# A change to a kernel

A Trainium2 kernel in raw Bass. Each change is traced through the code before it is run; then its result is given, and at the end why.

## The inputs

The reference program's inputs, by name, type and shape:

~~~text
x: float32 [32, 128, 512]
ctx_512: float32 [32, 128, 128]
g_xattn: float32 [1]
g_ffn: float32 [1]
L0_ffn_Wg1: float32 [8, 512]
L0_ffn_Wg2: float32 [8, 8]
L0_ffn_Wup: float32 [8, 256, 512]
L0_ffn_bup: float32 [8, 256]
L0_ffn_Wdown: float32 [8, 512, 256]
L0_ffn_bdown: float32 [8, 512]
~~~

## The kernel

This version passes the check below. Parts that the changes do not touch are left out, as marked.

~~~python
import concourse.bass as bass
from concourse import mybir
from contextlib import ExitStack
F32 = mybir.dt.float32
F32R = mybir.dt.float32r
BF16 = mybir.dt.bfloat16
I32 = mybir.dt.int32
U32 = mybir.dt.uint32
ALU = mybir.AluOpType
ACT = mybir.ActivationFunctionType
X_AXIS = mybir.AxisListType.X
P = 128
B, S, D = 32, 128, 512
KV, G, HD = 8, 4, 16
H = KV * G
E, HE = 8, 256
DC, HC = D // P, HE // P
PARTS = 6
QROWS = PARTS * HD
MROWS = 3
MHALF = KV // 2 * (G + 1)
MWIDE = 68
KQ = P + G * P
REGION = B * S + P
TILES = 2 * B * S // P + E - 1
ROWS = E * REGION
WCHUNK = 512
WCOLS = E * (DC * HE + HC * D)
DOWN0 = E * DC * HE
EPS = 1e-5
O_LOAD, O_NORM, O_QT, O_S, O_ST, O_OUT, O_GATE, O_ROUTE, O_SLOT = range(9)
STEPS = B + O_SLOT
LOOP0 = 12
MIXLAG = 4
MIXRING = 8
TURN_DVE = (0, 2, 4)
RING = 4
def valid(b, n=B):
    return not isinstance(b, int) or 0 <= b < n
def turned(k, b):
    on_dve = k in TURN_DVE
    mine = [j for j in range(KV) if (j in TURN_DVE) == on_dve]
    return on_dve, b * len(mine) + mine.index(k) + 1
def wait(eng, sem, value):
    if not isinstance(value, int) or value > 0:
        eng.wait_ge(sem, value)
def pipeline(eng, step, steps, first, last, unroll):
    for s in range(first):
        step(s, s % unroll)
    with eng.Fori(0, (last - first) // unroll) as i:
        for u in range(unroll):
            step(i * unroll + (first + u), (first + u) % unroll)
    for s in range(last, steps):
        step(s, s % unroll)
def tile_pipeline(eng, step):
    first, unroll = 8, 8
    last = first + (TILES - first) // unroll * unroll
    for s in range(first):
        step(s, s % unroll, s == 0)
    with eng.Fori(0, (last - first) // unroll) as i:
        for u in range(unroll):
            step(i * unroll + (first + u), u, u == 0)
    for s in range(last, TILES + 4):
        step(s, s % unroll, s == last)
def block_kernel(nc, x_d, ctx_d, gx_d, gf_d, wg1_d, wg2_d, w_d, bup_d, bdn_d, out_d):
    slots_d = nc.dram_tensor("slots", (ROWS, D), F32, kind="Internal").ap()
    y_d = nc.dram_tensor("expert_out", (TILES * P, D), F32, kind="Internal").ap()
    x2_d = nc.dram_tensor("x2_scratch", (B, S, D), F32, kind="Internal").ap()
    top = ExitStack()
    with top:
        def sb(name, shape, dt, stack=top):
            return stack.enter_context(nc.sbuf_tensor(name, shape, dt))
        def sem(name):
            return top.enter_context(nc.semaphore(name))
# ... lines 75 to 99 left out
        probs = sb("probs", [P, KV * G * S], F32, p1)
        o_sb = sb("o_sb", [P, G * S], F32, p1)
        x_res = [sb(f"x_res{i}", [P, D], F32, p1) for i in range(2)]
        z_t = sb("z_t", [P, D], F32, p1)
        nmax = [sb(f"nmax{i}", [P, H], F32, p1) for i in range(2)]
        nm_rem = sb("nm_rem", [P, H // 2], F32, p1)
        nm_parts = [sb(f"nm_parts{i}", [P, MWIDE], BF16, p1) for i in range(2)]
        mt_sb = [sb(f"mt_sb{i}", [MROWS * MHALF, S], BF16, p1) for i in range(2)]
        ident_b = sb("ident_b", [P, P], BF16, p1)
        before = sb("before", [P, P], BF16, p1)
        ones_b = sb("ones_b", [P, P], BF16, p1)
        wg1 = sb("wg1", [P, DC * E], F32, p1)
        wg2 = sb("wg2", [E, E], F32, p1)
        st_n = sb("st_n", [P, 6], F32, p1)
        mv_n = sb("mv_n", [P, 2], F32, p1)
        ve_n = sb("ve_n", [P, 1], F32, p1)
        rs_n = sb("rs_n", [P, 1], F32, p1)
        st_o = sb("st_o", [P, 6], F32, p1)
        mv_o = sb("mv_o", [P, 2], F32, p1)
        ve_o = sb("ve_o", [P, 1], F32, p1)
        rs_o = sb("rs_o", [P, 1], F32, p1)
        minus_half = sb("minus_half", [P, 1], F32, p1)
        eps = sb("eps", [P, 1], F32, p1)
        rden = sb("rden", [P, G * 4], F32, p1)
        th_sb = sb("th_sb", [E, S], F32, p1)
        lg_sb = [sb(f"lg_sb{i}", [P, E], F32, p1) for i in range(2)]
        top8 = sb("top8", [P, E], F32, p1)
        idx8 = sb("idx8", [P, E], U32, p1)
        idxf = sb("idxf", [P, 2], F32, p1)
        m1 = [sb(f"m1_{i}", [P, E], F32, p1) for i in range(2)]
        m2 = [sb(f"m2_{i}", [P, E], F32, p1) for i in range(2)]
        m12 = [sb(f"m12_{i}", [P, E], BF16, p1) for i in range(2)]
        pos = sb("pos", [P, E], F32, p1)
        junk = sb("junk", [P, 3 * E], F32, p1)
        slot_f = sb("slot_f", [P, 2], F32, p1)
        p1.close()
        p23 = ExitStack()
        r_in = [sb(f"r_in{i}", [P, D], F32, p23) for i in range(MIXRING)]
        coef = [sb(f"coef{i}", [P, B], F32, p23) for i in range(2)]
        rows_all = sb("rows_all", [P, 2 * B], I32, p23)
        p2 = ExitStack()
        bup = sb("bup", [P, E * HE], F32, p2)
        bdn = sb("bdn", [P, E * D], F32, p2)
        z_s = [sb(f"z_s{i}", [P, D], F32, p2) for i in range(RING)]
        zh = [sb(f"zh{i}", [P, D], F32R, p2) for i in range(2)]
        zl = [sb(f"zl{i}", [P, D], F32R, p2) for i in range(2)]
        u_sb = [sb(f"u_sb{i}", [P, HE], F32, p2) for i in range(2)]
        t_sb = [sb(f"t_sb{i}", [P, HE], F32, p2) for i in range(2)]
        h_sb = [sb(f"h_sb{i}", [P, HE], F32, p2) for i in range(2)]
        hh = [sb(f"hh{i}", [P, HE], F32R, p2) for i in range(2)]
        hl = [sb(f"hl{i}", [P, HE], F32R, p2) for i in range(2)]
        y_sb = [sb(f"y_sb{i}", [P, D], F32, p2) for i in range(2)]
        zeros = y_sb[1]
        count = sb("count", [P, E], F32, p2)
        ntile = sb("ntile", [P, E], F32, p2)
        tend = sb("tend", [P, E], F32, p2)
        tskip = sb("tskip", [P, E], F32, p2)
        past = sb("past", [P, TILES * E], F32, p2)
        pastw = sb("pastw", [P, TILES * E], F32, p2)
        tile_e = sb("tile_e", [P, TILES], F32, p2)
        tile_r = sb("tile_r", [P, TILES], F32, p2)
        tab_e = sb("tab_e", [P, TILES], I32, p2)
        tab_r = sb("tab_r", [P, TILES], I32, p2)
        upto = sb("upto", [P, E * E], F32, p2)
        upton = sb("upton", [P, E * E], F32, p2)
        live = sb("live", [P, TILES], F32, p2)
        row_f = sb("row_f", [P, TILES], F32, p2)
        pad_i = sb("pad_i", [P, E], I32, p2)
        drop = sb("drop", [P, E], F32, p2)
        shift = sb("shift", [P, 2 * B], F32, p2)
        egap = sb("egap", [P, B], F32, p2)
        sden = sb("sden", [P, B], F32, p2)
        p2.close()
        p23.close()
        p12.close()
        p3 = ExitStack()
        r_late = sb("r_late", [P, (B - MIXRING) * D], F32, p3)
        g_idx = [sb(f"g_idx{i}", [P, 2], I32, p3) for i in range(MIXRING)]
        y1 = [sb(f"y1_{i}", [P, D], F32, p3) for i in range(MIXRING)]
        y2 = [sb(f"y2_{i}", [P, D], F32, p3) for i in range(MIXRING)]
        p3.close()
        bank = [top.enter_context(nc.psum_tensor(f"bank{i}", [P, 512], F32)) for i in range(8)]
        s_ps, st_ps, qt_ps, bank_a, bank_b = bank[0:2], bank[2:4], bank[4:6], bank[6], bank[7]
        const_ready = sem("const_ready")
        const_dma = sem("const_dma")
        gate_ready = sem("gate_ready")
        x_loaded = [sem(f"x_loaded{i}") for i in range(2)]
        c_loaded = [sem(f"c_loaded{i}") for i in range(2)]
        res_loaded = [sem(f"res_loaded{i}") for i in range(2)]
        w_loaded = sem("w_loaded")
        w_hi_done, w_lo_done = sem("w_hi_done"), sem("w_lo_done")
        n_stats, n_mv, n_ve, n_rs, n_done = (sem(f"n_{n}") for n in ("stats", "mv", "ve", "rs", "done"))
        q_hi, q_rem, q_mid, q_lo = (sem(f"q_{n}") for n in ("hi", "rem", "mid", "lo"))
        k_hi, k_rem_done, k_mid, k_lo, v_done = (sem(n) for n in ("k_hi", "k_rem_done", "k_mid", "k_lo", "v_done"))
        qt_done, qt_act, qt_dve = sem("qt_done"), sem("qt_act"), sem("qt_dve")
        s_done, max_done = sem("s_done"), sem("max_done")
        nm_hi, nm_remd, nm_mid, nm_lo = (sem(f"nm_{n}") for n in ("hi", "remd", "mid", "lo"))
        mt_done, mt_copied = sem("mt_done"), sem("mt_copied")
        mrow = [sem(f"mrow{i}") for i in range(2)]
        st_done, exp_done, pv_done, o_copied, on_done = (
            sem(n) for n in ("st_done", "exp_done", "pv_done", "o_copied", "on_done"))
        rden_done, att_done, res_done = (sem(n) for n in ("rden_done", "att_done", "res_done"))
        res_stored = [sem(f"res_stored{i}") for i in range(2)]
        o_stats, o_mv, o_ve, o_rs, z_done = (sem(n) for n in ("o_stats", "o_mv", "o_ve", "o_rs", "z_done"))
        zt_done, zt_copied, lg1_done, th_done, lg2_done, lg_copied = (
            sem(n) for n in ("zt_done", "zt_copied", "lg1_done", "th_done", "lg2_done", "lg_copied"))
        top_done, idx_done, idxf_done, masks_done, m12_done, gap_done = (
            sem(n) for n in ("top_done", "idx_done", "idxf_done", "masks_done", "m12_done", "gap_done"))
        rank_done, pos_done, run_done, slot_done, sloti_done, slotall_done = (
            sem(n) for n in ("rank_done", "pos_done", "run_done", "slot_done", "sloti_done", "slotall_done"))
        scattered = [sem(f"scattered{i}") for i in range(RING)]
        phase1_over, phase2_over = sem("phase1_over"), sem("phase2_over")
        bup_loaded, bdn_loaded, scatter_over = sem("bup_loaded"), sem("bdn_loaded"), sem("scatter_over")
        zeros_done, tab_step, tab_done, pad_idx, pads_done, exp2_done, coef_step = (
            sem(n) for n in ("zeros_done", "tab_step", "tab_done", "pad_idx", "pads_done", "exp2_done", "coef_step"))
        tile_loaded = [sem(f"tile_loaded{i}") for i in range(RING)]
        ft_done, zh_done, zl_done, up_done, u_done, tanh_done, h_done = (
            sem(n) for n in ("ft_done", "zh_done", "zl_done", "up_done", "u_done", "tanh_done", "h_done"))
        ht_done, hh_done, hl_done, dn_done, y_done = (sem(n) for n in ("ht_done", "hh_done", "hl_done", "dn_done", "y_done"))
        y_stored = [sem(f"y_stored{i}") for i in range(2)]
        held = [sem(f"held{i}") for i in range(3)]
        gi_done = sem("gi_done")
        y1_loaded = [sem(f"y1_loaded{i}") for i in range(MIXRING)]
        y2_loaded = [sem(f"y2_loaded{i}") for i in range(MIXRING)]
        r_loaded = [sem(f"r_loaded{i}") for i in range(MIXRING)]
        mix1, mix2 = sem("mix1"), sem("mix2")
        stored = [sem(f"stored{i}") for i in range(MIXRING)]
        def expert_of(eng, t):
            return eng.value_load(tab_e[0:1, bass.ds(t, 1)], min_val=0, max_val=E - 1)
        block = top.enter_context(nc.Block())
        def ring2(b, p, per=16):
            return (b - p) * (per // 2) + per
        def ring4(b, q, per):
            return (b - q) * (per // 4) + per
        def mixed(b, q):
            return (b - q) * (16 // MIXRING) + 16
        def pad_slots(eng, half):
            eng.wait_ge(zeros_done, 1)
            eng.wait_ge(pad_idx, 1)
            for e in range(E // 2 * half, E // 2 * (half + 1)):
                row = eng.value_load(pad_i[0:1, e:e + 1], min_val=0, max_val=ROWS - P)
                eng.dma_start(slots_d[bass.ds(row, P), :], zeros[:, :]).then_inc(pads_done, 16)
        def residual(b):
            if isinstance(b, int) and b < MIXRING:
                return r_in[b][:, :]
            return r_late[:, bass.ds(b * D - MIXRING * D, D)]
        @block.sync
        def _(sp):
            sp.dma_start(gates_raw[:, 0:1], gx_d.rearrange("(a n) -> a n", a=1).to_broadcast([P, 1])).then_inc(const_dma, 16)
            sp.dma_start(gates_raw[:, 1:2], gf_d.rearrange("(a n) -> a n", a=1).to_broadcast([P, 1])).then_inc(const_dma, 16)
            sp.dma_start(wg1[:, :], wg1_d).then_inc(const_dma, 16)
            sp.dma_start(wg2[:, :], wg2_d).then_inc(const_dma, 16)
            def step(s, u):
                b, p = s - O_LOAD, (u - O_LOAD) % 2
                if valid(b):
                    wait(sp, q_lo, b - 1)
                    sp.dma_start(x_in[p][:, :], x_d[bass.ds(b, 1), :, :].rearrange("a s d -> (a s) d")).then_inc(x_loaded[p], 16)
                    wait(sp, k_hi, b - 1)
                    wait(sp, k_rem_done, b - 1)
                    wait(sp, v_done, b - 1)
                    sp.dma_start(c_in[p][:, :], ctx_d[bass.ds(b, 1), :, :].rearrange("a s d -> (a s) d")).then_inc(c_loaded[p], 16)
                    wait(sp, w_lo_done, b)
                    sp.dma_start(wst[:, :], w_d[bass.ds(b, 1), :, :].rearrange("a p n -> (a p) n")).then_inc(w_loaded, 16)
                b, p = s - O_ST, (u - O_ST) % 2
                if valid(b):
                    max_rows(b, p, 1)
                    wait(sp, z_done, b - 1)
                    wait(sp, res_stored[p], ring2(b - 2, p))
                    sp.dma_start(x_res[p][:, :], x_d[bass.ds(b, 1), :, :].rearrange("a s d -> (a s) d")).then_inc(res_loaded[p], 16)
                b, p = s - O_S, (u - O_S) % 2
                if valid(b):
                    max_rows(b, p, 0)
                b, p = s - O_OUT, (u - O_OUT) % 2
                if valid(b):
                    sp.wait_ge(res_done, b + 1)
                    sp.dma_start(x2_d[bass.ds(b, 1), :, :].rearrange("a s d -> (a s) d"), x_res[p][:, :]).then_inc(res_stored[p], 16)
            def max_rows(b, p, half):
                sp.wait_ge(mt_copied, 2 * b + half + 1)
                dst = kq[p][:, :].rearrange("r (m s) -> r m s", s=S)
                sp.dma_start(dst[QROWS:QROWS + MROWS, MHALF * half:MHALF * (half + 1), :],
                             mt_sb[half][:, :]).then_inc(mrow[half], 16)
            pipeline(sp, step, STEPS, LOOP0, B, RING)
            for p in range(2):
                sp.wait_ge(res_stored[p], ring2(B - 2 + p, p))
            sp.drain().then_inc(phase1_over, 1)
            sp.wait_ge(phase1_over, 4)
            pad_slots(sp, 0)
            sp.wait_ge(scatter_over, 1)
            sp.wait_ge(pads_done, 16 * E)
            sp.wait_ge(tab_done, 1)
            def tile_step(s, u, fresh):
                t, r = s, u % RING
                if valid(t, TILES):
                    row = sp.value_load(tab_r[0:1, bass.ds(t, 1)], min_val=0, max_val=ROWS - P)
                    wait(sp, ft_done, t - RING + 1)
                    sp.dma_start(z_s[r][:, :], slots_d[bass.ds(row, P), :]).then_inc(tile_loaded[r], 16)
                    if isinstance(t, int) and t == 1:
                        sp.dma_start(bup[:, :], bup_d.to_broadcast([P, E * HE])).then_inc(bup_loaded, 16)
                    if isinstance(t, int) and t == 3:
                        sp.dma_start(bdn[:, :], bdn_d.to_broadcast([P, E * D])).then_inc(bdn_loaded, 16)
                t, p = s - 4, u % 2
                if valid(t, TILES):
                    sp.wait_ge(y_done, t + 1)
                    sp.dma_start(y_d[bass.ds(t * P, P), :], y_sb[p][:, :]).then_inc(y_stored[p], 16)
            def load_residual(b, q):
                sp.dma_start(residual(b), x2_d[bass.ds(b, 1), :, :].rearrange("a s d -> (a s) d")).then_inc(r_loaded[q], 16)
            tile_pipeline(sp, tile_step)
            for q in range(MIXRING):
                load_residual(q, q)
            for p in range(2):
                last = TILES - 1 - (TILES - 1 - p) % 2
                sp.wait_ge(y_stored[p], ring2(last, p))
            sp.drain().then_inc(phase2_over, 1)
            sp.wait_ge(phase2_over, 5)
            def mix_step(s, q):
                b = s + MIXRING
                if valid(b):
                    sp.wait_ge(r_loaded[q], mixed(s, q))
                    load_residual(b, q)
                b, q = s - MIXLAG, (q - MIXLAG) % MIXRING
                if valid(b):
                    sp.wait_ge(mix2, b + 1)
                    sp.dma_start(out_d[bass.ds(b, 1), :, :].rearrange("a s d -> (a s) d"), residual(b)).then_inc(stored[q], 16)
            pipeline(sp, mix_step, B + MIXLAG, 2 * MIXRING, B - MIXRING, MIXRING)
            for q in range(MIXRING):
                sp.wait_ge(stored[q], mixed(B - MIXRING + q, q))
        @block.gpsimd
        def _(pool):
            g = nc.gpsimd
            def hold(i, n):
                wait(pool, held[i], n)
                g.tensor_tensor(tock[:, i:i + 1], tick[:, :], tick[:, :], ALU.mult).then_inc(held[i], 1)
            g.memset(ident_f[:, :], 0.0).then_inc(const_ready, 1)
            g.memset(ident_b[:, :], 0.0).then_inc(const_ready, 1)
            g.memset(before[:, :], 0.0).then_inc(const_ready, 1)
            g.memset(ones_b[:, :], 1.0).then_inc(const_ready, 1)
            g.memset(minus_half[:, :], -0.5).then_inc(const_ready, 1)
            g.memset(eps[:, :], EPS).then_inc(const_ready, 1)
            g.memset(tick[:, :], 1.0).then_inc(const_ready, 1)
            for i in range(RING):
                g.memset(v_aug[i][:, :], 0.0).then_inc(const_ready, 1)
            for i in range(2):
                g.memset(nm_parts[i][:, :], 1.0).then_inc(const_ready, 1)
            g.iota(ebase[:, :], [[REGION, E]], base=0, channel_multiplier=0,
                   allow_small_or_imprecise_dtypes=True).then_inc(const_ready, 1)
            g.iota(run[:, :], [[REGION, E]], base=0, channel_multiplier=0,
                   allow_small_or_imprecise_dtypes=True).then_inc(const_ready, 1)
            g.iota(iota_t[:, :], [[1, TILES]], base=0, channel_multiplier=0,
                   allow_small_or_imprecise_dtypes=True).then_inc(const_ready, 1)
            g.iota(e_diff[:, :], [[-1, E], [1, E]], base=0, channel_multiplier=0,
                   allow_small_or_imprecise_dtypes=True).then_inc(const_ready, 1)
            pool.wait_ge(const_ready, 17)
            for m in (ident_f, ident_b):
                g.affine_select(out=m[:, :], in_=m[:, :], compare_op=ALU.not_equal, fill=1.0, base=0,
                                pattern=[[-1, P]], channel_multiplier=1).then_inc(const_ready, 1)
            g.affine_select(out=before[:, :], in_=before[:, :], compare_op=ALU.is_ge, fill=1.0, base=0,
                            pattern=[[-1, P]], channel_multiplier=1).then_inc(const_ready, 1)
            last = g.memset(v_aug[0][:, :].rearrange("p (k c) -> p k c", c=32)[:, :, HD:HD + 1], 1.0)
            for i in range(1, RING):
                last = g.memset(v_aug[i][:, :].rearrange("p (k c) -> p k c", c=32)[:, :, HD:HD + 1], 1.0)
            last.then_inc(const_ready, 1)
            def step(s, u):
                b0 = s - O_LOAD
                b1, p1_ = s - O_NORM, (u - O_NORM) % 2
                b5, p5_, q5 = s - O_OUT, (u - O_OUT) % 2, (u - O_OUT) % RING
                b8, q8 = s - O_SLOT, (u - O_SLOT) % RING
                kn = k_nat[p1_][:, :].rearrange("p (k j d) -> p k j d", j=PARTS, d=HD)
                rem = k_rem[:, :].rearrange("p (k d) -> p k d", d=HD)
                qn = q_nat[p1_][:, :].rearrange("p (h j d) -> p h j d", j=4, d=HD)
                xv = x_in[p1_][:, :].rearrange("p (h d) -> p h d", d=HD)
                if valid(b1):
                    pool.wait_ge(w_hi_done, b1 + 1)
                    g.tensor_tensor(w_lo[:, bass.ds(b1 * WCHUNK, WCHUNK)], wst[:, :],
                                    w_hi[:, bass.ds(b1 * WCHUNK, WCHUNK)].bitcast(F32),
                                    ALU.subtract).then_inc(w_lo_done, 1)
                    pool.wait_ge(k_hi, b1 + 1)
                    g.tensor_tensor(rem, c_in[p1_][:, :].rearrange("p (k d) -> p k d", d=HD), kn[:, :, 3, :],
                                    ALU.subtract).then_inc(k_rem_done, 1)
                    pool.wait_ge(k_rem_done, b1 + 1)
                    g.tensor_tensor(kn[:, :, 1:6:4, :], rem.unsqueeze(2).to_broadcast([P, KV, 2, HD]),
                                    tick[:, :].unsqueeze(2).unsqueeze(3).to_broadcast([P, KV, 2, HD]),
                                    ALU.mult).then_inc(k_mid, 1)
                if valid(b8):
                    pool.wait_ge(sloti_done, b8 + 1)
                    hold(0, b8)
                    for j in range(2):
                        g.indirect_dma_start(
                            out=slots_d, out_offset=bass.IndirectOffsetOnAxis(ap=slot_i[q8][:, j:j + 1], axis=0),
                            in_=z[q8][:, :], in_offset=None).then_inc(scattered[q8], 16)
                if valid(b1):
                    pool.wait_ge(k_mid, b1 + 1)
                    g.tensor_tensor(kn[:, :, 0, :], rem, kn[:, :, 1, :], ALU.subtract).then_inc(k_lo, 1)
                    pool.wait_ge(q_hi, b1 + 1)
                    g.tensor_tensor(xv, xv, qn[:, :, 1, :], ALU.subtract).then_inc(q_rem, 1)
                if valid(b5):
                    pool.wait_ge(res_loaded[p5_], ring2(b5, p5_))
                    pool.wait_ge(att_done, 2 * b5 + 2)
                    g.tensor_tensor(x_res[p5_][:, :], x_res[p5_][:, :], z[q5][:, :], ALU.add).then_inc(res_done, 1)
                if valid(b1):
                    pool.wait_ge(q_mid, b1 + 1)
                    g.tensor_tensor(qn[:, :, 3, :], xv, qn[:, :, 2, :], ALU.subtract).then_inc(q_lo, 1)
                if valid(b0):
                    pool.wait_ge(n_mv, b0 + 1)
                    wait(pool, n_done, b0)
                    g.tensor_tensor(ve_n[:, :], mv_n[:, 1:2], eps[:, :], ALU.add).then_inc(n_ve, 1)
                    pool.wait_ge(n_ve, b0 + 1)
                    g.tensor_tensor(rs_n[:, :], ve_n[:, :], minus_half[:, :], ALU.pow).then_inc(n_rs, 1)
                if valid(b5):
                    pool.wait_ge(o_mv, b5 + 1)
                    g.tensor_tensor(ve_o[:, :], mv_o[:, 1:2], eps[:, :], ALU.add).then_inc(o_ve, 1)
                    pool.wait_ge(o_ve, b5 + 1)
                    g.tensor_tensor(rs_o[:, :], ve_o[:, :], minus_half[:, :], ALU.pow).then_inc(o_rs, 1)
            pipeline(pool, step, STEPS, LOOP0, B, RING)
            for q in range(RING):
                pool.wait_ge(scattered[q], ring4(B - RING + q, q, 32))
            pool.drain().then_inc(scatter_over, 1)
            pool.drain().then_inc(phase2_over, 1)
            pool.wait_ge(phase2_over, 5)
            def mix_step(s, q):
                b = s
                if isinstance(b, int) and b < MIXRING:
                    idx = rows_all[:, 2 * b:2 * b + 2]
                else:
                    pool.wait_ge(mix2, b - MIXRING + 1)
                    hold(1, b - MIXRING)
                    g.tensor_copy(g_idx[q][:, :], rows_all[:, bass.ds(b * 2, 2)]).then_inc(gi_done, 1)
                    pool.wait_ge(gi_done, b - MIXRING + 1)
                    hold(2, b - MIXRING)
                    idx = g_idx[q][:, :]
                for j, (y, done) in enumerate(((y1[q], y1_loaded[q]), (y2[q], y2_loaded[q]))):
                    g.indirect_dma_start(out=y[:, :], out_offset=None, in_=y_d,
                                         in_offset=bass.IndirectOffsetOnAxis(ap=idx[:, j:j + 1], axis=0)
                                         ).then_inc(done, 16)
            pipeline(pool, mix_step, B, 2 * MIXRING, B, MIXRING)
        @block.scalar
        def _(act):
            a = nc.scalar
            act.wait_ge(const_dma, 64)
            act.wait_ge(const_ready, 21)
            a.activation(gates[:, :], gates_raw[:, :], ACT.Tanh).then_inc(gate_ready, 1)
            act.wait_ge(gate_ready, 1)
            def step(s, u):
                b1, p1_, r1 = s - O_NORM, (u - O_NORM) % 2, (u - O_NORM) % RING
                b2, p2_ = s - O_QT, (u - O_QT) % 2
                b4 = s - O_ST
                b5 = s - O_OUT
                b6 = s - O_GATE
                for k in range(KV):
                    if valid(b4):
                        n = b4 * KV + k
                        act.wait_ge(st_done, n + 1)
                        if k == 0:
                            wait(act, pv_done, 2 * b4 - 1)
                        if k == 4:
                            wait(act, pv_done, 2 * b4)
                        a.activation(probs[:, k * G * S:(k + 1) * G * S], st_ps[k % 2][:, :], ACT.Exp,
                                     scale=HD ** -0.5).then_inc(exp_done, 1)
                    if k == 5 and valid(b1):
                        act.wait_ge(q_rem, b1 + 1)
                        a.activation(qn[:, :, 2, :], x_in[p1_][:, :].rearrange("p (h d) -> p h d", d=HD),
                                     ACT.Copy).then_inc(q_mid, 1)
                    if k not in TURN_DVE and valid(b2):
                        act.wait_ge(qt_done, b2 * KV + k + 1)
                        wait(act, st_done, (b2 - 2) * KV + k + 1)
                        a.activation(kq[p2_][0:QROWS, k * KQ:(k + 1) * KQ],
                                     qt_ps[k % 2][:, :].bitcast(BF16)[0:QROWS, 0:KQ], ACT.Copy).then_inc(qt_act, 1)
                    if k == 1 and valid(b5):
                        act.wait_ge(pv_done, 2 * b5 + 2)
                        act.wait_ge(on_done, 2 * b5 + 1)
                        a.activation(o_sb[:, :], bank_a[:, :], ACT.Copy).then_inc(o_copied, 1)
                    if k == 2 and valid(b6):
                        act.wait_ge(zt_done, b6 + 1)
                        wait(act, lg1_done, b6)
                        a.activation(z_t[:, :], bank_b[:, :], ACT.Copy).then_inc(zt_copied, 1)
                    if k == 0 and valid(b1):
                        act.wait_ge(c_loaded[p1_], ring2(b1, p1_))
                        wait(act, qt_done, (b1 - 1) * KV)
                        kn = k_nat[p1_][:, :].rearrange("p (k j d) -> p k j d", j=PARTS, d=HD)
                        a.activation(kn[:, :, 2:5, :], c_in[p1_][:, :].rearrange("p (k d) -> p k d", d=HD)
                                     .unsqueeze(2).to_broadcast([P, KV, 3, HD]), ACT.Copy).then_inc(k_hi, 1)
                    if k == 3 and valid(b1):
                        act.wait_ge(n_done, b1 + 1)
                        wait(act, qt_done, (b1 - 1) * KV)
                        qn = q_nat[p1_][:, :].rearrange("p (h j d) -> p h j d", j=4, d=HD)
                        a.activation(qn[:, :, 0:2, :], x_in[p1_][:, :].rearrange("p (h d) -> p h d", d=HD)
                                     .unsqueeze(2).to_broadcast([P, H, 2, HD]), ACT.Copy).then_inc(q_hi, 1)
                    if k == 4 and valid(b6):
                        act.wait_ge(lg1_done, b6 + 1)
                        wait(act, lg2_done, b6)
                        a.activation(th_sb[:, :], bank_a[0:E, 0:S], ACT.Tanh).then_inc(th_done, 1)
                    if k == 5 and valid(b4):
                        act.wait_ge(pv_done, 2 * b4 + 1)
                        wait(act, on_done, 2 * b4)
                        a.activation(o_sb[:, :], bank_a[:, :], ACT.Copy).then_inc(o_copied, 1)
                    if k == 6 and valid(b1):
                        wait(act, pv_done, 2 * (b1 - 3))
                        a.activation(v_aug[r1][:, :].rearrange("p (k c) -> p k c", c=32)[:, :, 0:HD],
                                     c_in[p1_][:, :].rearrange("p (k d) -> p k d", d=HD), ACT.Copy,
                                     scale=gates[:, 0:1]).then_inc(v_done, 1)
                    if k == 7 and valid(s):
                        act.wait_ge(w_loaded, 16 * (s + 1))
                        a.activation(w_hi[:, bass.ds(s * WCHUNK, WCHUNK)], wst[:, :], ACT.Copy).then_inc(w_hi_done, 1)
            pipeline(act, step, STEPS, LOOP0, B, RING)
            act.wait_ge(gap_done, B)
            act.drain().then_inc(phase1_over, 1)
            act.wait_ge(phase1_over, 4)
            pad_slots(act, 1)
            a.activation(egap[:, :], gap_all[:, :], ACT.Exp).then_inc(exp2_done, 1)
            def tile_step(s, u, fresh):
# ... lines 509 to 526 left out
        def _(dve):
# ... lines 528 to 549 left out
            def max_copy(b, half, src):
                dve.wait_ge(mt_done, 2 * b + half + 1)
                wait(dve, mrow[half], 16 * b)
                v.tensor_copy(mt_sb[half][:, :], src[:, :].bitcast(BF16)[0:MROWS * MHALF, 0:S]).then_inc(mt_copied, 1)
            def weights_sum(b, grp):
                o = bank_b[:, :].rearrange("p (g k c) -> p g k c", g=G, c=32)
                dve.wait_ge(on_done, 2 * b + grp + 1)
                v.reciprocal(rden[:, :].rearrange("p (g k) -> p g k", g=G), o[:, :, :, HD]).then_inc(rden_done, 1)
            def attend(b, q, grp):
                o = bank_b[:, :].rearrange("p (g k c) -> p g k c", g=G, c=32)
                dve.wait_ge(rden_done, 2 * b + grp + 1)
                if grp == 0:
                    wait(dve, scattered[q], ring4(b - RING, q, 32))
                v.tensor_tensor(
                    z[q][:, :].rearrange("p (k g d) -> p g k d", g=G, d=HD)[:, :, 4 * grp:4 * grp + 4, :],
                    o[:, :, :, 0:HD],
                    rden[:, :].rearrange("p (g k) -> p g k", g=G).unsqueeze(3).to_broadcast([P, G, 4, HD]),
                    ALU.mult).then_inc(att_done, 1)
            def step(s, u):
# ... lines 569 to 577 left out
                for k in range(KV):
                    if valid(b3):
                        n = b3 * KV + k
                        dve.wait_ge(s_done, n + 1)
                        v.tensor_reduce(nmax[p3_][:, k * G:(k + 1) * G],
                                        s_ps[k % 2][:, :].rearrange("p (g t) -> p g t", g=G),
                                        X_AXIS, ALU.max, negate=True).then_inc(max_done, 1)
                    if k in TURN_DVE and valid(b2):
                        dve.wait_ge(qt_done, b2 * KV + k + 1)
                        wait(dve, st_done, (b2 - 2) * KV + k + 1)
# ... lines 588 to 693 left out
            def step_of(ins):
                link[0] += 1
                ins.then_inc(tab_step, 1)
            def then(ins):
                step_of(ins)
                dve.wait_ge(tab_step, link[0])
# ... lines 700 to 738 left out
            def tile_step(s, u, fresh):
# ... lines 740 to 755 left out
                if valid(t, TILES):
                    e = expert[0]
                    if isinstance(t, int) and t == 0:
                        dve.wait_ge(bup_loaded, 16)
                    dve.wait_ge(up_done, t + 1)
# ... lines 761 to 768 left out
                if valid(t, TILES):
                    e = expert_of(dve, t) if fresh else expert[1]
                    if isinstance(t, int) and t == 0:
                        dve.wait_ge(bdn_loaded, 16)
                    dve.wait_ge(dn_done, t + 1)
# ... lines 774 to 778 left out
            def mix_step(s, q):
                b = s
                dve.wait_ge(r_loaded[q], mixed(b, q))
                dve.wait_ge(y1_loaded[q], mixed(b, q))
                v.scalar_tensor_tensor(residual(b), y1[q][:, :], coef[0][:, bass.ds(b, 1)], residual(b),
                                       ALU.mult, ALU.add).then_inc(mix1, 1)
                dve.wait_ge(mix1, b + 1)
                dve.wait_ge(y2_loaded[q], mixed(b, q))
                v.scalar_tensor_tensor(residual(b), y2[q][:, :], coef[1][:, bass.ds(b, 1)], residual(b),
                                       ALU.mult, ALU.add).then_inc(mix2, 1)
            pipeline(dve, mix_step, B, MIXRING, B, MIXRING)
        @block.tensor
        def _(pe):
# ... lines 792 to 794 left out
            def step(s, u):
# ... lines 796 to 802 left out
                def weighted_sum(b, r, grp):
                    for j in range(4):
                        k = 4 * grp + j
                        last = t_.matmul(bank_a[32 * j:32 * j + 32, :], v_aug[r][:, 32 * k:32 * k + 32],
                                         probs[:, k * G * S:(k + 1) * G * S], start=True, stop=True,
                                         tile_position=(0, 32 * j))
                    last.then_inc(pv_done, 1)
                def rows_back(b, grp):
                    pe.wait_ge(o_copied, 2 * b + grp + 1)
                    for g_ in range(G):
                        last = t_.transpose(bank_b[:, P * g_:P * g_ + P], o_sb[:, S * g_:S * g_ + S], ident_f[:, :])
                    last.then_inc(on_done, 1)
                def turn_maxima(b, half, dst):
                    pe.wait_ge(nm_lo, 2 * b + half + 1)
                    t_.transpose(dst[:, :].bitcast(BF16)[0:MWIDE, 0:S], nm_parts[half][:, :],
                                 ident_b[:, :]).then_inc(mt_done, 1)
                for k in range(KV):
# ... lines 820 to 851 left out
                    if k == 0:
# ... lines 853 to 858 left out
                        if valid(b4):
# ... lines 860 to 863 left out
                            turn_maxima(b4, 1, bank_a)
                    if k == 1 and valid(b5):
                        pe.wait_ge(exp_done, KV * b5 + KV)
                        if valid(b4):
# ... lines 868 to 870 left out
                        weighted_sum(b5, r5, 1)
                    if k == 2 and valid(b6):
                        pe.wait_ge(z_done, b6 + 1)
                        if valid(b5):
# ... lines 875 to 879 left out
                        last.then_inc(zt_done, 1)
                    if k == 3 and valid(b5):
                        if valid(b6):
                            pe.wait_ge(zt_copied, b6 + 1)
                        else:
                            pe.wait_ge(att_done, 2 * b5 + 1)
                        rows_back(b5, 1)
                    if k == 4 and valid(b6):
                        pe.wait_ge(zt_copied, b6 + 1)
                        if valid(b5):
# ... lines 890 to 895 left out
                        last.then_inc(lg1_done, 1)
                    if k == 5 and valid(b4):
                        pe.wait_ge(exp_done, KV * b4 + 4)
                        pe.wait_ge(v_done, b4 + 1)
# ... lines 900 to 905 left out
                        weighted_sum(b4, r4, 0)
                    if k == 5 and valid(b3):
                        if valid(b5):
                            pe.wait_ge(att_done, 2 * b5 + 2)
# ... lines 910 to 978 left out
_INS = ["x", "ctx_512", "g_xattn", "g_ffn", "wg1", "wg2", "w", "bup", "bdn"]
def kernel(x, ctx_512, g_xattn, g_ffn, L0_ffn_Wg1, L0_ffn_Wg2, L0_ffn_Wup, L0_ffn_bup, L0_ffn_Wdown, L0_ffn_bdown):
# ... lines 981 to 997 left out
    for name in _INS:
        a = np.ascontiguousarray(data[name])
        arrays[f"in_{name}"] = a
        args.append(nc.dram_tensor(f"in_{name}", a.shape, mybir.dt.from_np(a.dtype), kind="ExternalInput").ap())
    out = nc.dram_tensor("out", (B, S, D), F32, kind="ExternalOutput").ap()
# ... lines 1003 to 1006 left out
~~~

## The check

Each version is built for the chip and then run in the instruction-level simulator with its race detector on. The run must end, and the outputs must be finite and agree with the reference within bounds. A version can fail by a data race, a semaphore race, a deadlock, NaN or inf, wrong values, a read of memory that it has not written, or a refusal by the build. The simulator fills memory that was never written with NaN and refuses most reads of bytes that still belong to an earlier tile.

## Change 1, to the kernel above

~~~diff
--- before.py
+++ after.py
@@ -297,6 +297,8 @@
                         sp.dma_start(bup[:, :], bup_d.to_broadcast([P, E * HE])).then_inc(bup_loaded, 16)
                     if isinstance(t, int) and t == 3:
                         sp.dma_start(bdn[:, :], bdn_d.to_broadcast([P, E * D])).then_inc(bdn_loaded, 16)
+                if isinstance(s, int) and 0 <= s - (TILES - MIXRING) < MIXRING:
+                    load_residual(s - (TILES - MIXRING), s - (TILES - MIXRING))
                 t, p = s - 4, u % 2
                 if valid(t, TILES):
                     sp.wait_ge(y_done, t + 1)
@@ -304,8 +306,6 @@
             def load_residual(b, q):
                 sp.dma_start(residual(b), x2_d[bass.ds(b, 1), :, :].rearrange("a s d -> (a s) d")).then_inc(r_loaded[q], 16)
             tile_pipeline(sp, tile_step)
-            for q in range(MIXRING):
-                load_residual(q, q)
             for p in range(2):
                 last = TILES - 1 - (TILES - 1 - p) % 2
                 sp.wait_ge(y_stored[p], ring2(last, p))
~~~

### Trace

1. The diff, hunk by hunk.
   - Hunk 1 adds, in SP's `tile_step` between the tile load and the `y_d` store, a conditional `load_residual(s - (TILES - MIXRING), ...)`. It touches DRAM `x2_d`, SBUF `r_in[0..7]` and semaphores `r_loaded[0..7]`.
   - Hunk 2 deletes the loop `for q in range(MIXRING): load_residual(q, q)` after `tile_pipeline(sp, tile_step)`. It touches the same buffers and semaphores.

2. Name binding. `load_residual` is defined after `tile_step` but before `tile_pipeline(sp, tile_step)`. It is looked up only when `tile_step` runs, so the name exists by then. Closed by the order of `def load_residual` and the call.

3. Is the earlier write to `r_in` safe in space? `r_in` lives in `p23`. The phase 2 buffers live in `p2`, opened while `p23` is still open (`p2.close()` precedes `p23.close()`). So `z_s`, `y_sb`, `bup` and the rest do not overlap `r_in`. `r_in` can overlap `p1` buffers, because `p1.close()` comes before it. SP reaches the tiles only after `sp.wait_ge(phase1_over, 4)` and `sp.wait_ge(scatter_over, 1)`. The printed SP and ACT parts add one each to `phase1_over` after a drain, and Pool drains before `scatter_over`. The DVE and PE increments are in left-out lines, but this gate also guarded the old position. No new overlap appears, since the move stays inside phase 2.

4. Is `x2_d` complete at that time? SP waits `res_stored[p]` to `ring2(B - 2 + p, p)` = 30·8 + 16 = 256 for both p, which is 16 stores of 16 each. The Trainium skill's DMA page says that the full increment means all data landed. The reads from `x2_d` are ordered after the writes.

5. Loop bounds. `TILES = 2*32*128//128 + 8 - 1 = 71`. In `tile_pipeline`, `first, unroll = 8, 8` and `last = 8 + (71 - 8)//8*8 = 8 + 56 = 64`. The three parts are:
   - Python steps s = 0..7, integers.
   - `eng.Fori(0, 7)` with `step(i * unroll + (first + u), u, u == 0)`, covering 8..63 as expressions of the loop register.
   - Python steps s = 64..74, integers.

6. Which steps satisfy the new condition? `TILES - MIXRING = 63`, so the test asks for integer s in 63..70.
   - First trip, s = 0: 0 - 63 = -63, no load.
   - Middle trip, i = 3, u = 0 (s is 32 at run time): s is not an `int`, no load.
   - Last loop trip, i = 6, u = 7: the run-time value is 48 + 15 = 63, but s is still the expression, so `isinstance(s, int)` is false. The body is emitted once for all trips, with no load in it.
   - s = 64: `load_residual(1, 1)`. s = 70: `load_residual(7, 7)`. s = 71: 8 < 8 fails.
   
   The emitted loads are b = 1..7. `load_residual(0, 0)` is emitted nowhere.

7. Could another line load b = 0? The only other call is in SP's `mix_step`, with `b = s + MIXRING`, so 8 upward. `r_loaded[0]` receives its first increment from b = 8 at s = 0, and that sits behind `sp.wait_ge(r_loaded[q], mixed(s, q))`. `mixed(0, 0) = 0*2 + 16 = 16`. The semaphore is 0, and its only remaining source is behind this wait on the same queue. SP stops there.

8. The other engines. DVE `mix_step` at b = 0 executes `dve.wait_ge(r_loaded[0], 16)`, which is never met, so `mix1` and `mix2` do not rise. Pool issues gathers for b = 0..7, then stops at `pool.wait_ge(mix2, 1)` for b = 8. SP would reach its `mix2` wait only at s = 4 and never gets there. No increment frees any of them.

9. Does anything fail earlier? The seven loads are in distinct `r_in[q]` with distinct `r_loaded[q]`, one in flight each, so no semaphore is shared. SP's waits on `y_done` and `y_stored` do not depend on the loads, and DVE's tile work has no printed use of `r_in`. The `phase2_over` barrier is unchanged and is reached. No NaN read of `r_in[0]` occurs, since DVE waits before reading it. Unprinted lines of `tile_step` on other engines are not changed.

10. Weighing. The moved loads are otherwise ordered, but the window starts at 63 while the integer tail starts at 64. The missing load of residual 0 leaves `r_loaded[0]` at 0 on every schedule. The forecast is a hang at the start of the mix phase, with SP and DVE both waiting for 16.

Verdict before the run: it deadlocks (chance of passing: 2 in 100).

### Result

The version deadlocked.

~~~text
DeadlockException: Deadlock detected!
simulate(): machine quiescent with 8 timeline(s) still parked — deadlock:
  Core 0: SP waits for an instruction of its own.
  The program has branches, so an instruction said to be still to come may never run.
  Core 0: SP is stuck at I-1009 (DMACopy, kernel.py:307): r_loaded0 (Sem226) is 0 and must be >= 16. SP I-1009 (DMACopy, kernel.py:307) would add 16, but SP is stuck at it; 2 more instructions would add to it.
  Core 0: ACT is stuck at I-11984 (EventSemaphore): barrier_Pool_Activation_PE_DVE_SP_release (Sem97) is 0 and must be >= 1. PL I-11993 (EventSemaphore) would add 4, but comes 164 instructions after I-1845, where PL is stuck.
  Core 0: DVE is stuck at I-6244 (EventSemaphore, just before kernel.py:783): r_loaded0 (Sem226) is 0 and must be >= 16. SP I-1009 (DMACopy, kernel.py:307) would add 16, but SP is stuck at it; 2 more instructions would add to it.
  Core 0: PE is stuck at I-11986 (EventSemaphore): barrier_Pool_Activation_PE_DVE_SP_release (Sem97) is 0 and must be >= 1. PL I-11993 (EventSemaphore) would add 4, but comes 164 instructions after I-1845, where PL is stuck.
  Core 0: PL is stuck at I-1845 (TensorTensor, kernel.py:331): mix2 (Sem235) is 0 and must be >= 1. DVE I-6248 (TensorScalarPtr, kernel.py:787) would add 1, but comes 3 instructions after I-6244, where DVE is stuck; 15 more instructions would add to it.
~~~

## Trying a fix

Step 6 found it: the window starts at s = 63, inside the Fori, while integer steps resume at 64. `load_residual(0, 0)` is never emitted, so SP I-1009 and DVE I-6244 wait for 16 on `r_loaded0`, which is 0. The repair must supply eight integer steps.

~~~diff
--- before.py
+++ after.py
@@ -298,6 +298,6 @@
                     if isinstance(t, int) and t == 3:
                         sp.dma_start(bdn[:, :], bdn_d.to_broadcast([P, E * D])).then_inc(bdn_loaded, 16)
-                if isinstance(s, int) and 0 <= s - (TILES - MIXRING) < MIXRING:
-                    load_residual(s - (TILES - MIXRING), s - (TILES - MIXRING))
+                if isinstance(s, int) and 0 <= s - (TILES - MIXRING + 1) < MIXRING:
+                    load_residual(s - (TILES - MIXRING + 1), s - (TILES - MIXRING + 1))
                 t, p = s - 4, u % 2
                 if valid(t, TILES):
~~~

The window becomes s = 64 to 71, all plain integers below TILES + 4 = 75, and emits `load_residual` once for each of 0 to 7. Each `r_loaded[q]` then gets 16 before the mix phase. Step 71 has no tile load, but the condition stands outside `valid(t, TILES)`. Space is unchanged, and seven of the loads already ran in this region. The remaining risk is a fault in the mix phase that the hang hid. Chance of passing: 96 in 100.

The patched version passed the check.

The run confirms that the eight loads at `s` = 64 to 71 let the mix phase complete; the patched version was not run on a chip. The patch cures the fault without an added wait. It keeps the change's aim, giving up only one step of lead: each load stands one tile step later than the change meant it to, still ahead of the last `y_d` stores. The try said that the repair must supply eight integer steps, which is too strict: by the printed code, keeping the changed window and issuing `load_residual(0, 0)` after `tile_pipeline(sp, tile_step)` would also emit all eight loads (not run).

## Why change 1 failed

A test on `isinstance(s, int)` cannot fire inside the `Fori(0, 7)` of `tile_pipeline` here, where `s` is an expression and the body is emitted once for all trips. The rule comes from the code of `tile_pipeline`. Before the change, `for q in range(MIXRING)` counted 0 to 7 itself, whatever `s` was. A chip would hang too (not run), since no instruction can meet the wait; the Trainium skill's page on debugging hangs lists unsatisfiable semaphore waits as a cause.

The trace in hindsight. The forecast was right. Step 6 decided it by setting the window 63..70 against the integer tail that step 5 starts at 64, and step 7 showed that no other load can free the wait. Step 8's order also holds. Step 3 leaned on left-out lines for the DVE and PE increments of `phase1_over`, and step 9 assumed that the left-out `tile_step` lines do not use `r_in`. The failing run settles that the phase barriers are passed, because SP, DVE and Pool are all stuck in their `mix_step` code. The patched version's pass supports the assumption about `r_in`, with all eight loads in the tile tail.

To carry over. When a block is moved into a step function that is partly unrolled in Python and partly run under `Fori`, and is guarded by `isinstance(s, int)`, list the integer values of `s` and check that every required index falls among them, both ends included.
